# A change to a kernel

A Trainium2 kernel in Tile for eight cores. Each change is traced through the code before it is run; then its result is given, and at the end why.

## The inputs

From the reference program:

~~~python
kernel_name = 'mk_conv_attn_hybrid_d2_conv_nchw256_r4_436eb7'
~~~

The reference program's inputs, by name, type and shape, before any split over the cores:

~~~text
x: bfloat16 [16, 64, 16, 16]
L0_conv_W1: bfloat16 [64, 64]
L0_conv_b1: bfloat16 [64]
L0_conv_Wl: bfloat16 [9, 256, 128]
L0_conv_bl: bfloat16 [9, 128]
L0_conv_Wr: bfloat16 [9, 256, 128]
L0_conv_Wf: bfloat16 [128, 256]
L0_conv_bf: bfloat16 [256]
L0_conv_W2: bfloat16 [64, 64]
L0_conv_b2: bfloat16 [64]
L1_attn_W_in: bfloat16 [64, 256]
L1_attn_b_in: bfloat16 [256]
L1_attn_W_conv: bfloat16 [128, 128]
L1_attn_b_conv: bfloat16 [128]
L1_attn_A_log: bfloat16 [128, 16]
L1_attn_W_bc: bfloat16 [128, 32]
L1_attn_b_bc: bfloat16 [32]
L1_attn_W_dt: bfloat16 [128, 128]
L1_attn_b_dt: bfloat16 [128]
L1_attn_W_out: bfloat16 [128, 64]
L1_attn_b_out: bfloat16 [64]
L1_ffn_Wr: bfloat16 [64, 8]
L1_ffn_br: bfloat16 [8]
L1_ffn_ln_g: bfloat16 [8, 64]
L1_ffn_ln_b: bfloat16 [8, 64]
L1_ffn_W1: bfloat16 [8, 64, 256]
L1_ffn_b1: bfloat16 [8, 256]
L1_ffn_W2: bfloat16 [8, 256, 64]
L1_ffn_b2: bfloat16 [8, 64]
~~~

## The kernel

This version passes the check below.

~~~python
import contextlib
import ml_dtypes
import numpy as np
import concourse.bass as bass
import concourse.tile as tile
from concourse import mybir
F = mybir.ActivationFunctionType
A = mybir.AluOpType
BF = mybir.dt.bfloat16
F32 = mybir.dt.float32
EDGES = [("A", "B"), ("B", "A"), ("A", "C"), ("C", "A"), ("B", "C"), ("C", "B"), ("A", "A"), ("B", "B"), ("C", "C")]
NODES = {"A": (0, 32), "B": (32, 48), "C": (48, 64)}
TYPES = "ABC"
def input_shard_spec():
    return {"x": (("core_a", "core_b", "hbm"), None, None, None)}
def const_tables():
    eye = np.eye(128, dtype=np.float32)
    M = np.zeros((128, 134), np.float32)
    mask = np.zeros((128, 134), np.float32)
    ind9 = np.zeros((128, 128), np.float32)
    for b in range(2):
        M[np.arange(64), 64 * b + np.arange(64)] = 1
        mask[64 * b : 64 * b + 64, 64 * b : 64 * b + 64] = 1
        for ti, t in enumerate(TYPES):
            lo, hi = NODES[t]
            M[lo:hi, 128 + 2 * ti + b] = 1.0 / (hi - lo)
            mask[64 * b : 64 * b + 64, 128 + 2 * ti + b] = 1
            for i, e in enumerate(EDGES):
                if e[1] == t:
                    ind9[i, 64 * b + lo : 64 * b + hi] = 1
    pair = np.kron(np.eye(64), np.full((2, 2), 0.5)).astype(np.float32)
    bd = np.kron(np.eye(2), np.full((64, 64), 1.0 / 64)).astype(np.float32)
    bd0 = np.zeros((128, 128), np.float32)
    bd0[0:64] = 1.0 / 64
    cent = eye - bd
    Ez = np.zeros((128, 248), np.float32)
    Ez[np.arange(128), 120 + np.arange(128) // 16] = 1
    diag8 = np.tile(np.eye(8, dtype=np.float32).reshape(1, 64), (128, 1))
    S = np.zeros((128, 16, 8, 16), np.float32)
    for k in range(128):
        S[k, k // 8, k % 8, :] = 1
    b16 = lambda v: np.ascontiguousarray(v.reshape(128, -1).astype(ml_dtypes.bfloat16))
    raw = lambda v: np.ascontiguousarray(v).view(ml_dtypes.bfloat16)
    t1 = dict(pair=raw(pair), ident=b16(eye), M=b16(M), mask=b16(mask))
    t4 = dict(cent=b16(cent))
    t5 = dict(ind9=b16(ind9))
    t2 = dict(bd=b16(bd), bd0=b16(bd0), Ez=b16(Ez), diag8=b16(diag8))
    t3 = dict(S=b16(S))
    out = []
    for t in (t1, t2, t3, t4, t5):
        pos, cols = {}, 0
        for k, v in t.items():
            pos[k] = (cols, cols + v.shape[1])
            cols += v.shape[1]
        out.append((np.concatenate(list(t.values()), axis=1), pos))
    return out
def kernel(tc, ins, outs):
    nc = tc.nc
    out = outs[0]
    (c1v, c1p), (c2v, c2p), (c3v, c3p), (c4v, _), (c5v, _) = const_tables()
    with (
        tc.sbuf_pool(name="w", bufs=1) as wp,
        tc.sbuf_pool(name="s", bufs=2) as sp,
        tc.sbuf_pool(name="c", bufs=3) as cp,
        tc.sbuf_pool(name="a", bufs=12) as ap_,
        tc.psum_pool(name="big", bufs=3) as pbig,
        tc.psum_pool(name="mm", bufs=2) as pmm,
        tc.psum_pool(name="y", bufs=3) as py,
    ):
        def mm(dt=F32):
            return pmm.tile([128, 512], dt, name="mm")
        def big():
            return pbig.tile([128, 2, 256], F32, name="big")
        def W(shape, name, dt=BF):
            return wp.tile(shape, dt, name=name)
        ordered = contextlib.ExitStack()
        ordered.enter_context(tc.manual_schedule())
        q = nc.sync
        g = nc.gpsimd
        dup = lambda ap, n: ap.unsqueeze(0).broadcast_to([2, *n])
        half = lambda t: t[:]
        x = W([128, 256], "x")
        q.dma_start(out=x[:], in_=ins["x"][:].rearrange("b c h w -> (b c) (h w)"))
        c1 = W(list(c1v.shape), "c1")
        q.dma_start(out=c1[:], in_=nc.inline_tensor(c1v, "const_table_1")[:])
        w1d = W([128, 64], "w1d")
        q.dma_start(out=w1d[:], in_=dup(ins["L0_conv_W1"][:], [64, 64]))
        nc.scalar.preload_act_table_set("natural_log_exp_and_others")
        w1T = W([128, 129], "w1T")
        nc.vector.memset(w1T[64:128, :], 0.0)
        g.dma_start(out=w1T[0:64, 128:129], in_=ins["L0_conv_b1"][:].unsqueeze(1))
        wr = W([128, 9, 2, 128], "wr")
        for t in range(3):
            q.dma_start(out=wr[:, 3 * t : 3 * t + 3], in_=ins["L0_conv_Wr"][3 * t : 3 * t + 3].rearrange("i (p j) h -> p i j h", j=2))
        wl = W([128, 9, 2, 128], "wl")
        for t in range(3):
            q.dma_start(out=wl[:, 3 * t : 3 * t + 3], in_=ins["L0_conv_Wl"][3 * t : 3 * t + 3].rearrange("i (p j) h -> p i j h", j=2))
        w2bd = W([128, 128], "w2bd")
        nc.vector.memset(w2bd[:], 0.0)
        for b in range(2):
            r = slice(64 * b, 64 * b + 64)
            q.dma_start(out=w2bd[r, r], in_=ins["L0_conv_W2"][:])
        cent = W([128, 128], "cent")
        q.dma_start(out=cent[:], in_=nc.inline_tensor(c4v, "const_table_4")[:])
        cent = cent[:]
        wz = W([128, 512], "wz")
        nc.vector.memset(wz[:], 0.0)
        wf = W([128, 256], "wf")
        q.dma_start(out=wf[:], in_=ins["L0_conv_Wf"][:])
        bl = W([9, 128], "bl")
        g.dma_start(out=bl[:], in_=ins["L0_conv_bl"][:])
        ind9 = W([9, 128], "ind9")
        g.dma_start(out=ind9[:], in_=nc.inline_tensor(c5v[0:9], "const_table_5")[:])
        bfr = W([1, 256], "bfr")
        g.dma_start(out=bfr[:], in_=ins["L0_conv_bf"][:].unsqueeze(0))
        b2col = W([128, 1], "b2col")
        g.dma_start(out=b2col[:], in_=dup(ins["L0_conv_b2"][:].unsqueeze(1), [64, 1]))
        ones = W([1, 256], "ones")
        nc.vector.memset(ones[:], 1.0)
        epsb = W([128, 1], "epsb", F32)
        nc.vector.memset(epsb[:], 1e-5)
        vec = W([32, 128], "vec")
        nc.vector.memset(vec[:], 0.0)
        wfu = W([128, 2, 128], "wfu")
        nc.gpsimd.memset(wfu[:], 0.0)
        wing = W([128, 2, 128], "wing")
        nc.vector.memset(wing[:], 0.0)
        R = W([128, 2, 72], "R")
        nc.vector.memset(R[:], 0.0)
        win = W([128, 256], "win")
        q.dma_start(out=win[:], in_=dup(ins["L1_attn_W_in"][:], [64, 256]))
        wconv = W([128, 128], "wconv")
        q.dma_start(out=wconv[:], in_=ins["L1_attn_W_conv"][:])
        c2 = W(list(c2v.shape), "c2")
        q.dma_start(out=c2[:], in_=nc.inline_tensor(c2v, "const_table_2")[:])
        wdt = W([128, 128], "wdt")
        q.dma_start(out=wdt[:], in_=ins["L1_attn_W_dt"][:])
        wbc = W([128, 32], "wbc")
        q.dma_start(out=wbc[:], in_=ins["L1_attn_W_bc"][:])
        lgb = W([16, 64], "lgb")
        q.dma_start(out=lgb[0:8, :], in_=ins["L1_ffn_ln_g"][:])
        q.dma_start(out=lgb[8:16, :], in_=ins["L1_ffn_ln_b"][:])
        w1f = W([64, 8, 256], "w1f")
        q.dma_start(out=w1f[:], in_=ins["L1_ffn_W1"][:].rearrange("e d h -> d e h"))
        b1f = W([8, 256], "b1f")
        q.dma_start(out=b1f[:], in_=ins["L1_ffn_b1"][:])
        wrt = W([64, 8], "wrt")
        q.dma_start(out=wrt[:], in_=ins["L1_ffn_Wr"][:])
        brr = W([1, 8], "brr")
        q.dma_start(out=brr[:], in_=ins["L1_ffn_br"][:].unsqueeze(0))
        wout = W([128, 64], "wout")
        q.dma_start(out=wout[:], in_=ins["L1_attn_W_out"][:])
        woT = W([64, 129], "woT")
        q.dma_start(out=woT[:, 128:129], in_=ins["L1_attn_b_out"][:].unsqueeze(1))
        bo = W([1, 72], "bo")
        q.dma_start(out=bo[:, 0:64], in_=ins["L1_attn_b_out"][:].unsqueeze(0))
        c3 = W(list(c3v.shape), "c3")
        q.dma_start(out=c3[:], in_=nc.inline_tensor(c3v, "const_table_3")[:])
        w2f = W([128, 8, 2, 64], "w2f")
        q.dma_start(out=w2f[:], in_=ins["L1_ffn_W2"][:].rearrange("e (p j) d -> p e j d", j=2))
        b2f = W([8, 64], "b2f")
        q.dma_start(out=b2f[:], in_=ins["L1_ffn_b2"][:])
        g.dma_start(out=vec[0:16, :], in_=ins["L1_attn_A_log"][:].rearrange("(g c) n -> g (c n)", c=8))
        g.dma_start(out=vec[16:18, :], in_=ins["L1_attn_b_in"][:].rearrange("(a b) -> a b", a=2))
        g.dma_start(out=vec[18:19, :], in_=ins["L1_attn_b_conv"][:].unsqueeze(0))
        g.dma_start(out=vec[19:20, :], in_=ins["L1_attn_b_dt"][:].unsqueeze(0))
        g.dma_start(
            out=vec[20:22, :].rearrange("k (c n) -> k c n", n=16),
            in_=ins["L1_attn_b_bc"][:].rearrange("(k n) -> k n", k=2).unsqueeze(1).broadcast_to([2, 8, 16]),
        )
        part1 = lambda k: c1[:, c1p[k][0] : c1p[k][1]]
        part2 = lambda k: c2[:, c2p[k][0] : c2p[k][1]]
        pair = part1("pair").bitcast(F32)
        ident, M, mask = part1("ident"), part1("M"), part1("mask")
        bd, bd0, Ez, diag8 = (part2(k) for k in ("bd", "bd0", "Ez", "diag8"))
        S = c3[:].rearrange("p (g m) -> p g m", g=16)
        junk = py.tile([128, 512], F32, name="yp")
        def warm(n, cols=512):
            for _ in range(n):
                nc.tensor.matmul(junk[:, 0:cols], wz[:, 0:128], wz[:, 0:cols], start=True, stop=True)
        warm(5)
        warm(2, 256)
        warm(1, 128)
        st = W([128, 6], "st", F32)
        nc.vector.bn_stats(st[:], x[:])
        mv = W([128, 2], "mv", F32)
        nc.vector.bn_aggr(mv[:], st[:])
        nc.vector.scalar_tensor_tensor(mv[:, 1:2], mv[:, 0:1], mv[:, 0:1], mv[:, 1:2], A.mult, A.add)
        pw1 = mm(BF)
        pg = mm()
        nc.tensor.matmul(pg[:, 0:2], pair, mv[:], start=True, stop=True)
        nc.tensor.transpose(pw1[0:64, 0:128], w1d[:], ident)
        nc.scalar.copy(w1T[0:64, 0:128], pw1[0:64, 0:128])
        pxc = big()
        pxcv = pxc[:, 0, :]
        warm(2, 256)
        pw1b = big()
        nc.tensor.matmul(pw1b[:, 0, 0:134], w1T[:, 0:128], M, start=True, stop=True)
        pb1 = big()
        nc.tensor.matmul(pb1[0:1, 0, 0:134], w1T[:, 128:129], M, start=True, stop=True)
        po = py.tile([128, 512], F32, name="yp")
        warm(3, 256)
        gm = W([128, 2], "gm", F32)
        nc.vector.tensor_copy(gm[:], pg[:, 0:2])
        gv = W([128, 1], "gv", F32)
        nc.vector.scalar_tensor_tensor(gv[:], gm[:, 0:1], gm[:, 0:1], gm[:, 1:2], A.mult, A.subtract)
        gr = W([128, 1], "gr", F32)
        nc.scalar.activation(gr[:], gv[:], F.Ln, bias=epsb[:], scale=-1.0)
        nc.scalar.activation(gr[:], gr[:], F.Exp, scale=-0.5)
        w1bd = W([128, 134], "w1bd")
        nc.vector.tensor_mul(w1bd[:], pw1b[:, 0, 0:134], mask)
        b1row = W([1, 134], "b1row")
        nc.scalar.copy(b1row[:], pb1[0:1, 0, 0:134])
        xn = W([128, 256], "xn")
        nc.vector.tensor_scalar(xn[:], x[:], gm[:, 0:1], gr[:], A.subtract, A.mult)
        xv = xn[:].rearrange("p (f j) -> p j f", j=2)
        hf = W([128, 2, 134], "hf")
        phs = []
        for j in range(2):
            ph = mm()
            nc.tensor.matmul(ph[:, 0:134], xv[:, j, :], w1bd[:], start=True, stop=False)
            nc.tensor.matmul(ph[:, 0:134], ones[:, 0:128], b1row[:], start=False, stop=True)
            (nc.vector.tensor_copy if j == 0 else nc.scalar.copy)(hf[:, j, :], ph[:, 0:134])
        ov = po[:, 0:128].rearrange("p (b n) -> p b n", b=2)
        nc.tensor.matmul(po[:, 0:128], bl[:], ind9[:], start=True, stop=False)
        pf = big()
        nc.tensor.matmul(pf[:, 0, :], ones[:, 0:128], bfr[:], start=True, stop=False)
        for i, (src, dst) in enumerate(EDGES):
            lo, hi = NODES[dst]
            for j in range(2):
                nc.tensor.matmul(
                    ov[:, :, lo:hi], wr[:, i, j, :],
                    hf[:, j, 0:128].rearrange("p (b n) -> p b n", b=2)[:, :, lo:hi],
                    start=False, stop=False,
                )
        for i, (src, dst) in enumerate(EDGES):
            lo, hi = NODES[dst]
            m = 128 + 2 * TYPES.index(src)
            for j in range(2):
                nc.tensor.matmul(
                    ov[:, :, lo:hi], wl[:, i, j, :],
                    hf[:, j, m : m + 2].unsqueeze(2).broadcast_to([128, 2, hi - lo]),
                    start=False, stop=(i == 8 and j == 1),
                )
        pw2 = mm(BF)
        nc.tensor.transpose(pw2[:, 0:128], w2bd[:], ident)
        w2T = W([128, 128], "w2T")
        nc.vector.tensor_copy(w2T[:], pw2[:, 0:128])
        orl = W([128, 128], "orl")
        nc.scalar.activation(orl[:], po[:, 0:128], F.Relu, scale=1.0 / 3)
        pT2 = mm(BF)
        nc.tensor.transpose(pT2[:, 0:128], win[:, 0:128], ident)
        winT = W([128, 128], "winT")
        nc.vector.tensor_copy(winT[:], pT2[:, 0:128])
        nc.tensor.matmul(pf[:, 0, :], orl[:], wf[:], start=False, stop=True)
        pw2c = mm()
        nc.tensor.matmul(pw2c[:, 0:128], w2T[:], cent, start=True, stop=True)
        w2c = W([128, 128], "w2c")
        nc.scalar.copy(w2c[:], pw2c[:, 0:128])
        of = W([128, 256], "of")
        nc.vector.tensor_copy(of[:], pf[:, 0, :])
        b2bc = b2col[:, 0:1].broadcast_to([128, 256])
        nc.tensor.matmul(pxcv, cent, x[:], start=True, stop=False)
        nc.tensor.matmul(pxcv, cent, b2bc, start=False, stop=False)
        nc.tensor.matmul(pxcv, w2c[:], of[:], start=False, stop=True)
        pT = mm(BF)
        nc.tensor.transpose(pT[:, 0:32], vec[:], ident[0:32, 0:32])
        vt = W([128, 32], "vt", F32)
        binb = W([128, 1], "binb")
        nc.vector.tensor_copy(binb[:], pT[:, 16:17])
        nc.vector.tensor_copy(vt[:], pT[:, 0:32])
        pwf = mm()
        nc.tensor.matmul(pwf[:, 0:128], winT[:], wconv[:], start=True, stop=True)
        nc.tensor.matmul(pwf[:, 128:129], wconv[:], binb[:], start=True, stop=True)
        for b in range(2):
            r = slice(64 * b, 64 * b + 64)
            nc.vector.tensor_copy(wfu[r, b, :], pwf[r, 0:128])
            nc.gpsimd.tensor_copy(wing[r, b, :], win[r, 128:256])
        sq = W([128, 256], "sq")
        nc.scalar.activation(sq[:], pxcv, F.Square)
        aneg = W([128, 16], "aneg", F32)
        nc.scalar.activation(aneg[:], vt[:, 0:16], F.Exp)
        xcb = W([128, 256], "xcb")
        nc.vector.tensor_copy(xcb[:], pxcv)
        bfu = W([128, 2], "bfu", F32)
        nc.vector.tensor_add(bfu[:, 0:1], pwf[:, 128:129], vt[:, 18:19])
        nc.vector.tensor_scalar(bfu[:, 1:2], bfu[:, 0:1], -1.0, None, A.mult)
        warm(1)
        pvv = big()
        nc.tensor.matmul(pvv[:, 0, :], bd0, sq[:], start=True, stop=True)
        warm(2)
        pz0 = big()
        nc.tensor.matmul(pz0[:, 0, :], wfu[:, 0, :], xcb[:], start=True, stop=True)
        lr = W([128, 2, 256], "lr", F32)
        nc.scalar.activation(lr[:, 0, :], pvv[:, 0, :], F.Ln, bias=epsb[:])
        nc.scalar.activation(lr[:, 0, :], lr[:, 0, :], F.Exp, scale=-0.5)
        nc.tensor.matmul(pvv[:, 1, :], bd, sq[:], start=True, stop=True)
        tch = W([128, 256], "tch")
        pt = py.tile([128, 512], F32, name="yp")
        nc.tensor.matmul(pt[:, 0:256], ident, x[:], start=True, stop=False)
        nc.tensor.matmul(pt[:, 0:256], ident, b2bc, start=False, stop=False)
        nc.tensor.matmul(pt[:, 0:256], w2bd[:], of[:], start=False, stop=True)
        warm(2)
        xl = W([128, 256], "xl")
        wbr = W([128, 2, 8, 16], "wbr")
        nc.gpsimd.tensor_copy(wbr[:], wbc[:].rearrange("p (k n) -> p k n", k=2).unsqueeze(2).broadcast_to([128, 2, 8, 16]))
        w1a = W([128, 8, 256], "w1a")
        nc.gpsimd.memset(w1a[64:128], 0.0)
        xas = [W([128, 256], f"xa{b}") for b in range(2)]
        for b in range(2):
            nc.gpsimd.memset(xas[b][64:128, :], 0.0)
            nc.gpsimd.memset(xas[b][64:65, :], 1.0)
        nvt = W([128, 32], "nvt", F32)
        xc = W([128, 2, 256], "xc")
        dt = W([128, 2, 256], "dt")
        u = W([128, 2, 256], "u")
        gate = W([128, 2, 256], "gate")
        bcs = [[W([128, 256], f"bc{b}{k}") for k in range(2)] for b in range(2)]
        uss = [W([128, 16, 256], f"us{b}") for b in range(2)]
        wo = W([128, 72], "wo")
        brb = W([128, 8], "brb", F32)
        lgbT = W([64, 16], "lgbT", F32)
        b30 = W([128, 1], "b30", F32)
        def sigmoid(src, nbias, shape, name):
            e = sp.tile(shape, F32, name=name)
            nc.scalar.activation(e[:], src, F.Exp, bias=nbias, scale=-1.0)
            nc.scalar.activation(e[:], e[:], F.Ln, bias=1.0)
            nc.scalar.activation(e[:], e[:], F.Exp, scale=-1.0)
            return e
        def front_a(b):
            if b == 0:
                z = W([128, 256], "z0", F32)
                nc.vector.tensor_mul(z[:], pz0[:, 0, :], lr[:, 0, :])
            else:
                pz = big()
                nc.tensor.matmul(pz[:, 0, :], wfu[:, b, :], xl[:], start=True, stop=True)
                z = pz[:, 0, :]
            e = sigmoid(z[:] if b == 0 else z, bfu[:, 1:2], [128, 256], "sg")
            yield
            nc.vector.scalar_tensor_tensor(xc[:, b, :], z[:] if b == 0 else z, bfu[:, 0:1], e[:], A.add, A.mult)
        def front_b(b):
            pdt, pbc = big(), big()
            nc.tensor.matmul(pdt[:, 0, :], wdt[:], xc[:, b, :], start=True, stop=True)
            if b == 0:
                pdt2 = py.tile([128, 512], F32, name="yp")
                nc.tensor.matmul(pdt2[:, 0:256], wdt[:], xc[:, b, :], start=True, stop=True)
            for k in range(2):
                nc.tensor.matmul(pbc[:, k, :], wbr[:, k].rearrange("p c n -> p (c n)"), xc[:, b, :], start=True, stop=True)
            e2 = sp.tile([128, 256], F32, name="sp")
            nc.scalar.activation(e2[:], pdt[:, 0, :], F.Exp, bias=vt[:, 19:20])
            nc.scalar.activation(e2[:], e2[:], F.Ln, bias=1.0)
            m30 = sp.tile([128, 256], F32, name="m30")
            if b == 0:
                for k in range(2):
                    nc.scalar.activation(bcs[b][k][:], pbc[:, k, :], F.Identity, bias=vt[:, 20 + k : 21 + k])
                nc.scalar.copy(tch[:], pt[:, 0:256])
                nc.vector.tensor_scalar(m30[:], pdt2[:, 0:256], vt[:, 19:20], 30.0, A.add, A.max)
                nc.vector.memset(dt[:, b, 0:1], 1e30)
                nc.vector.tensor_tensor(dt[:, b, 1:256], e2[:, 1:256], m30[:, 1:256], A.min)
                nc.vector.scalar_tensor_tensor(u[:, b, 0:1], e2[:, 0:1], m30[:, 0:1], xc[:, b, 0:1], A.min, A.mult)
                nc.vector.tensor_mul(u[:, b, 1:256], dt[:, b, 1:256], xc[:, b, 1:256])
            else:
                nc.scalar.activation(m30[:], pdt[:, 0, :], F.Relu, bias=b30[:])
                for k in range(2):
                    nc.scalar.activation(bcs[b][k][:], pbc[:, k, :], F.Identity, bias=vt[:, 20 + k : 21 + k])
                yield
                nc.vector.scalar_tensor_tensor(dt[:, b, :], m30[:], 30.0, e2[:], A.add, A.min)
                yield
                nc.vector.tensor_mul(u[:, b, :], dt[:, b, :], xc[:, b, :])
            for gi in range(4 if b == 0 else 0, 16):
                nc.sync.dma_start(out=uss[b][:, gi, :], in_=u[8 * gi : 8 * gi + 8, b, :].unsqueeze(1).broadcast_to([8, 16, 256]))
            if b == 1:
                yield
                nc.vector.memset(dt[:, b, 0:1], 1e30)
        def gates_a():
            pgt = big()
            for b in range(2):
                nc.tensor.matmul(pgt[:, b, :], wing[:, b, :], xl[:], start=True, stop=True)
            e = sigmoid(pgt[:], nvt[:, 17:18], [128, 2, 256], "sgg")
            yield
            nc.vector.scalar_tensor_tensor(gate[:], pgt[:], vt[:, 17:18], e[:], A.add, A.mult)
        def prep_a():
            pl = mm(BF)
            nc.tensor.transpose(pl[0:64, 0:16], lgb[:], ident[0:16, 0:16])
            nc.vector.tensor_scalar(lgbT[:, 0:8], pl[0:64, 0:8], (1.0 + 1e-5) ** -0.5, None, A.mult)
            nc.vector.tensor_copy(lgbT[:, 8:16], pl[0:64, 8:16])
            nc.vector.tensor_scalar(nvt[:], vt[:], -1.0, None, A.mult)
            nc.vector.tensor_scalar(aneg[:], aneg[:], -1.0, None, A.mult)
            nc.vector.tensor_scalar(b30[:], vt[:, 19:20], -30.0, None, A.add)
        def prep_w1(es):
            for e in es:
                nc.vector.tensor_scalar(w1a[0:64, e, :], w1f[:, e, :], lgbT[:, e : e + 1], None, A.mult)
        def prep_b():
            zb = W([64, 8, 8], "zb")
            nc.gpsimd.tensor_mul(zb[:], diag8[0:64, :].rearrange("p (e k) -> p e k", e=8), lgbT[:, 8:16].unsqueeze(2).broadcast_to([64, 8, 8]))
            pr = mm()
            c64 = cent[0:64, 0:64]
            nc.tensor.matmul(pr[0:64, 0:8], c64, wrt[:], start=True, stop=True)
            nc.tensor.matmul(pr[64:128, 0:8], c64, wrt[:], start=True, stop=True)
            nc.tensor.matmul(pr[:, 8:16], ones[:, 0:128], brr[:], start=True, stop=True)
            pwT = mm(BF)
            nc.tensor.transpose(pwT[0:64, 0:128], wout[:], ident)
            nc.scalar.copy(R[0:64, 0, 64:72], pr[0:64, 0:8])
            nc.scalar.copy(R[64:128, 1, 64:72], pr[64:128, 0:8])
            nc.scalar.copy(brb[:], pr[:, 8:16])
            nc.scalar.copy(woT[:, 0:128], pwT[0:64, 0:128])
            yield
            pbb = mm()
            nc.tensor.matmul(pbb[0:8, 0:256], ident[0:8, 0:8], b1f[:], start=True, stop=False)
            for e in range(8):
                nc.tensor.matmul(pbb[0:8, 0:256], zb[:, e, :], w1f[:, e, :], start=False, stop=(e == 7))
            b1e = W([8, 256], "b1e")
            nc.scalar.copy(b1e[:], pbb[0:8, 0:256])
            nc.sync.dma_start(out=w1a[64:65, :, :], in_=b1e[:])
            yield
            pwo = mm()
            nc.tensor.matmul(pwo[:, 0:8], woT[:, 0:128], R[0:64, 0, 64:72], start=True, stop=True)
            nc.tensor.matmul(pwo[0:1, 8:16], woT[:, 128:129], R[0:64, 0, 64:72], start=True, stop=True)
            nc.scalar.copy(wo[:, 64:72], pwo[:, 0:8])
            nc.scalar.copy(bo[:, 64:72], pwo[0:1, 8:16])
            yield
        mines = [W([128, 256], f"mine{b}") for b in range(2)]
        nc.gpsimd.tensor_copy(R[0:64, 0, 0:64], ident[0:64, 0:64])
        nc.gpsimd.tensor_copy(R[64:128, 1, 0:64], ident[64:128, 64:128])
        nc.gpsimd.tensor_copy(wo[:, 0:64], wout[:])
        yps, a_, bb_ = {}, {}, {}
        fl = lambda t: t[:].rearrange("p k t -> p (k t)")
        four = lambda t: fl(t).rearrange("p (g t) -> p g t", g=4)
        POOL_BB = (3, 6, 8, 12, 14)
        a1 = W([128, 2, 16, 128], "a1", F32)
        h1 = W([128, 16, 128], "h1")
        tss = [slice(128 * i, 128 * i + 128) for i in range(2)]
        def split(s):
            return (s - 8) // 4, 4 * (s % 4)
        def decay(s):
            b, c = divmod(s, 8)
            pa = big()
            for k in (0, 1, 0, 1) if s > 1 else (0, 1):
                nc.tensor.matmul(pa[:, k, :], S[:, 2 * c + k, :], dt[:, b, :], start=True, stop=True)
            if b == 0:
                a_[s] = ap_.tile([128, 2, 256], F32, name="a")
            for k in range(2):
                gi = 2 * c + k
                sc = aneg[:, gi : gi + 1]
                if b == 0:
                    nc.scalar.activation(a_[s][:, k, :], pa[:, k, :], F.Exp, scale=sc)
                else:
                    nc.scalar.activation(a1[:, :, gi, :], pa[:, k, :].rearrange("p (h t) -> p h t", h=2), F.Exp, scale=sc)
        def drive(s):
            b, c = divmod(s, 8)
            bb = cp.tile([128, 2, 256], BF, name="bb", bufs=6)
            eng = nc.gpsimd if s in POOL_BB else nc.vector
            if s < 2:
                brep = bcs[b][0][:].unsqueeze(1).broadcast_to([128, 2, 256])
                pu = mm()[:].rearrange("p (k t) -> p k t", k=2)
                for k in range(2):
                    nc.tensor.matmul(pu[:, k, :], S[:, 2 * c + k, :], u[:, b, :], start=True, stop=True)
                for k in (0, 1) if s == 0 else (slice(0, 2),):
                    nc.vector.tensor_mul(bb[:, k], pu[:, k], brep[:, k])
            elif b == 0:
                brep = bcs[b][0][:].unsqueeze(1).broadcast_to([128, 2, 256])
                eng.tensor_mul(bb[:], uss[b][:, 2 * c : 2 * c + 2, :], brep)
            else:
                h, g0 = split(s)
                brep = bcs[b][0][:, tss[h]].unsqueeze(1).broadcast_to([128, 4, 128])
                eng.tensor_mul(four(bb), uss[b][:, g0 : g0 + 4, tss[h]], brep)
            bb_[s] = bb
        hs = {}
        def scan(s):
            bb = fl(bb_.pop(s))
            op = nc.vector.tensor_tensor_scan
            if s < 8:
                h = cp.tile([128, 2, 256], BF, name="h")
                a = fl(a_.pop(s))
                for r in (slice(0, 256), slice(256, 512)) if s == 0 else (slice(0, 512),):
                    op(fl(h)[:, r], a[:, r], bb[:, r], 0.0, A.mult, A.add)
                hs[s] = h[:]
                return
            half, g0 = split(s)
            if half == 0:
                h = h1[:, g0 : g0 + 4, :]
                op(h.rearrange("p g t -> p (g t)"), a1[:, 0, g0 : g0 + 4, :].rearrange("p g t -> p (g t)"), bb, 0.0, A.mult, A.add)
                hs[s] = h
            else:
                h = cp.tile([128, 2, 256], BF, name="h")
                for k in range(4):
                    op(fl(h)[:, tss4[k]], a1[:, 1, g0 + k, :], bb[:, tss4[k]], h1[:, g0 + k, 127:128], A.mult, A.add)
                hs[s] = four(h)
        tss4 = [slice(128 * i, 128 * i + 128) for i in range(4)]
        hcs = {}
        def read(s):
            b, c = divmod(s, 8)
            hc = cp.tile([128, 2, 256], BF, name="hc", bufs=6)
            eng = nc.vector if s == 15 else nc.gpsimd
            if b == 0:
                eng.tensor_mul(hc[:], hs.pop(s), bcs[b][1][:].unsqueeze(1).broadcast_to([128, 2, 256]))
            else:
                h, g0 = split(s)
                eng.tensor_mul(four(hc), hs.pop(s), bcs[b][1][:, tss[h]].unsqueeze(1).broadcast_to([128, 4, 128]))
            hcs[s] = hc
        def gather(s):
            hc = hcs.pop(s)
            if s < 8:
                key, g0, n, w = 0, 2 * s, 2, 256
                src = hc[:]
            else:
                h, g0 = split(s)
                key, n, w, src = 1 + h, 4, 128, four(hc)
            if g0 == 0:
                yps[key] = py.tile([128, 512], F32, name="yp")
            for k in range(n):
                gi = g0 + k
                nc.tensor.matmul(yps[key][:, 0:w], Ez[:, 120 - 8 * gi : 248 - 8 * gi], src[:, k, :], start=(gi == 0), stop=(gi == 15))
        eps = 1e-5
        eps2 = W([128, 1], "eps2", F32)
        nc.gpsimd.memset(eps2[:], eps * eps / (1.0 + eps))
        mh = W([128, 2], "mh", F32)
        nc.gpsimd.memset(mh[:], -0.5)
        epk = W([128, 2], "epk", F32)
        nc.gpsimd.memset(epk[:, 0:1], eps * eps / (1.0 + eps))
        nc.gpsimd.memset(epk[:, 1:2], eps)
        def warm2(n):
            for _ in range(n):
                t = big()
                nc.tensor.matmul(t[:].rearrange("p k t -> p (k t)"), wz[:, 0:128], wz[:], start=True, stop=True)
        b8 = lambda t: t.unsqueeze(2).broadcast_to([128, 2, 8])
        class Ffn:
            def __init__(self, b):
                self.b, self.r = b, slice(64 * b, 64 * b + 64)
                self.phs, self.hes, self.pyes, self.pes = {}, {}, {}, {}
            def head(self):
                self.p2 = mm()[:, 0:144].rearrange("p (i d) -> p i d", i=2)
                for i in range(2):
                    nc.tensor.matmul(self.p2[:, i, :], tch[:, tss[i]], R[:, self.b, :], start=(i == 0), stop=False)
                    nc.tensor.matmul(self.p2[:, i, :], ones[:, 0:128], bo[:], start=False, stop=False)
            def tokens(self):
                yg = sp.tile([128, 256], BF, name="yg")
                nc.vector.tensor_mul(yg[:], yps[self.b][:, 0:256], gate[:, self.b, :])
                for i in range(2):
                    nc.tensor.matmul(self.p2[:, i, :], yg[:, tss[i]], wo[:], start=False, stop=(i == 1))
            def stats(self):
                s6 = sp.tile([128, 2, 6], F32, name="s6")
                self.mv2 = sp.tile([128, 2, 2], F32, name="mv2")
                for i in range(2):
                    nc.vector.bn_stats(s6[:, i, :], self.p2[:, i, 0:64])
                for i in range(2):
                    nc.vector.bn_aggr(self.mv2[:, i, :], s6[:, i, :])
                self.rs = sp.tile([128, 2, 2], F32, name="rs")
                var = self.mv2[:, :, 1]
                if self.b == 0:
                    nc.scalar.activation(self.rs[:, 0, :], var, F.Ln, bias=eps2[:])
                    nc.scalar.activation(self.rs[:, 1, :], var, F.Ln, bias=epsb[:])
                    nc.scalar.activation(self.rs[:], self.rs[:], F.Exp, scale=-0.5)
                    nc.scalar.preload_act_table_set("gelu_and_others")
                else:
                    vv = sp.tile([128, 2, 2], F32, name="vv")
                    nc.vector.tensor_tensor(vv[:], var.unsqueeze(1).broadcast_to([128, 2, 2]), epk[:].unsqueeze(2).broadcast_to([128, 2, 2]), A.add)
                    for k in range(2):
                        nc.gpsimd.tensor_tensor(self.rs[:, k, :], vv[:, k, :], mh[:], A.pow)
            def norm(self):
                xt = sp.tile([128, 2, 64], BF, name="xt")
                px = pbig.tile([128, 1024], BF, name="big")
                mv2, rs, p2 = self.mv2, self.rs, self.p2
                xa = xas[self.b]
                if self.b == 0:
                    nmr = sp.tile([128, 2], F32, name="nmr")
                    nc.vector.scalar_tensor_tensor(nmr[:], mv2[:, :, 0], -1.0, rs[:, 0, :], A.mult, A.mult)
                for i in range(2):
                    if self.b == 0:
                        nc.scalar.activation(xt[:, i, :], p2[:, i, 0:64], F.Identity, bias=nmr[:, i : i + 1], scale=rs[:, 0, i : i + 1])
                    else:
                        nc.vector.tensor_scalar(xt[:, i, :], p2[:, i, 0:64], mv2[:, i, 0:1], rs[:, 0, i : i + 1], A.subtract, A.mult)
                    nc.tensor.transpose(px[0:64, tss[i]], xt[:, i, :], ident)
                self.tb = sp.tile([128, 2, 64], BF, name="tb")
                nc.scalar.copy(self.tb[:], p2[:, :, 0:64])
                if self.b == 0:
                    nc.scalar.copy(xa[0:64, :], px[0:64, 0:256])
                else:
                    nc.vector.tensor_copy(xa[0:64, :], px[0:64, 0:256])
            def route(self):
                self.lg = sp.tile([128, 2, 8], F32, name="lg")
                self.m8 = sp.tile([128, 2, 8], F32, name="m8")
                for i in range(2):
                    nc.vector.scalar_tensor_tensor(self.lg[:, i, :], self.p2[:, i, 64:72], self.rs[:, 1, i : i + 1], brb[:], A.mult, A.add)
                for i in range(2):
                    nc.vector.max(self.m8[:, i, :], self.lg[:, i, :])
                self.df = sp.tile([128, 2], F32, name="df")
                nc.vector.tensor_sub(self.df[:], self.m8[:, :, 0], self.m8[:, :, 1])
                self.wt = sp.tile([128, 2, 8], F32, name="wt")
                self.wa = sp.tile([128, 2, 8], F32, name="wa")
                nc.vector.tensor_tensor(self.wa[:], self.lg[:], b8(self.m8[:, :, 1]), A.is_ge)
                nc.vector.tensor_tensor(self.wt[:], self.lg[:], b8(self.m8[:, :, 0]), A.is_ge)
            def tanh(self):
                self.th = sp.tile([128, 2], F32, name="th")
                nc.scalar.activation(self.th[:], self.df[:], F.Tanh, scale=0.5)
            def w2(self):
                self.w2s = sp.tile([128, 2], F32, name="w2s")
                nc.scalar.activation(self.w2s[:], self.th[:], F.Copy, bias=0.5, scale=-0.5)
            def weights(self):
                wt, wa = self.wt, self.wa
                self.wtb = wtb = sp.tile([128, 2, 8], BF, name="wtb")
                self.wT = sp.tile([8, 256], BF, name="wT")
                nc.vector.tensor_mul(wa[:], wa[:], b8(self.w2s[:]))
                nc.vector.tensor_mul(wt[:], wt[:], b8(self.th[:]))
                nc.vector.tensor_add(wtb[:], wt[:], wa[:])
                nc.vector.tensor_add(wt[:], wt[:], wa[:])
            def weights_t(self):
                pwt = pbig.tile([128, 1024], BF, name="big") if self.b == 0 else pmm.tile([128, 1024], BF, name="mm")
                for i in range(2):
                    nc.tensor.transpose(pwt[0:8, tss[i]], self.wtb[:, i, :], ident)
                (nc.scalar.copy if self.b == 0 else nc.vector.tensor_copy)(self.wT[:], pwt[0:8, 0:256])
            def hidden(self, e):
                self.phs[e] = big()
                for j in (0, 1, 0, 1) if self.b == 0 and e < 4 else (0, 1):
                    nc.tensor.matmul(self.phs[e][:, j, :], w1a[:, e, :].rearrange("p (f j) -> p j f", j=2)[:, j, :], xas[self.b][:], start=True, stop=True)
            def residual(self):
                self.pfin = mm()
                for i in range(2):
                    nc.tensor.matmul(self.pfin[self.r, tss[i]], self.tb[:, i, :], ident, start=(i == 0), stop=False)
            def gelu(self, e):
                self.hes[e] = cp.tile([128, 2, 256], BF, name="he", bufs=6)
                nc.scalar.activation(self.hes[e][:], self.phs.pop(e)[:], F.Gelu)
            def down(self, es, k):
                y = self.pyes[k] = py.tile([128, 2, 2, 64], F32, name="yp")
                for n, e in enumerate(es):
                    he = self.hes.pop(e)
                    for i in range(2):
                        for j in range(2):
                            nc.tensor.matmul(y[:, i, n, :], he[:, j, tss[i]], w2f[:, e, j, :], start=(n == 0 and i == 0 and j == 0), stop=(e == es[-1] and i == 1 and j == 1))
                    yield
            def weigh(self, es, k):
                n, e = len(es), es[0]
                self.pes[k] = cp.tile([128, 2, 2, 64], BF, name="pe", bufs=5)
                nc.vector.tensor_mul(self.pes[k][:, :, 0:n, :], self.pyes.pop(k)[:, :, 0:n, :], self.wt[:, :, e : e + n].unsqueeze(3).broadcast_to([128, 2, n, 64]))
            def total(self, es, k, last=False):
                pe = self.pes.pop(k)
                for i in range(2):
                    for m in range(len(es)):
                        nc.tensor.matmul(self.pfin[self.r, tss[i]], pe[:, i, m, :], ident, start=False, stop=(last and i == 1 and m == len(es) - 1))
            def bias(self):
                nc.tensor.matmul(self.pfin[self.r, 0:256], b2f[:], self.wT[:], start=False, stop=False)
            def done(self):
                (nc.vector.tensor_copy if self.b == 0 else nc.scalar.copy)(mines[self.b][self.r, :], self.pfin[self.r, 0:256])
        class Half:
            def __init__(self, h):
                self.h, self.t = h, tss[h]
                self.phs, self.hes, self.pyes, self.pes = {}, {}, {}, {}
            def tokens(self):
                if self.h == 0:
                    sh["p2"] = mm()
                p2 = self.p2 = sh["p2"][:, 72 * self.h : 72 * self.h + 72]
                nc.tensor.matmul(p2, tch[:, self.t], R[:, 1, :], start=True, stop=False)
                nc.tensor.matmul(p2, ones[:, 0:128], bo[:], start=False, stop=False)
                yg = sp.tile([128, 128], BF, name="ygh")
                nc.vector.tensor_mul(yg[:], yps[1 + self.h][:, 0:128], gate[:, 1, self.t])
                nc.tensor.matmul(p2, yg[:], wo[:], start=False, stop=True)
            def stats(self):
                s6 = sp.tile([128, 6], F32, name="s6h")
                self.mv2 = sp.tile([128, 2], F32, name="mv2h")
                nc.vector.bn_stats(s6[:], self.p2[:, 0:64])
                nc.vector.bn_aggr(self.mv2[:], s6[:])
                self.rs = sp.tile([128, 2], F32, name="rsh")
                vv = sp.tile([128, 2], F32, name="vvh")
                nc.vector.tensor_tensor(vv[:], self.mv2[:, 1:2].broadcast_to([128, 2]), epk[:], A.add)
                nc.gpsimd.tensor_tensor(self.rs[:], vv[:], mh[:], A.pow)
            def norm(self):
                xt = sp.tile([128, 64], BF, name="xth")
                px = pbig.tile([128, 1024], BF, name="big")
                nc.vector.tensor_scalar(xt[:], self.p2[:, 0:64], self.mv2[:, 0:1], self.rs[:, 0:1], A.subtract, A.mult)
                nc.tensor.transpose(px[0:64, 0:128], xt[:], ident)
                (nc.scalar.copy if self.h == 0 else nc.vector.tensor_copy)(xas[1][0:64, self.t], px[0:64, 0:128])
            def keep(self):
                self.tb = sp.tile([128, 64], BF, name="tbh")
                nc.scalar.copy(self.tb[:], self.p2[:, 0:64])
            def route(self):
                lg = sp.tile([128, 8], F32, name="lgh")
                m8 = sp.tile([128, 8], F32, name="m8h")
                nc.vector.scalar_tensor_tensor(lg[:], self.p2[:, 64:72], self.rs[:, 1:2], brb[:], A.mult, A.add)
                nc.vector.max(m8[:], lg[:])
                self.df = sp.tile([128, 1], F32, name="dfh")
                nc.vector.tensor_sub(self.df[:], m8[:, 0:1], m8[:, 1:2])
                self.wt = sp.tile([128, 8], F32, name="wth")
                self.wa = sp.tile([128, 8], F32, name="wah")
                nc.vector.tensor_scalar(self.wa[:], lg[:], m8[:, 1:2], None, A.is_ge)
                nc.vector.tensor_scalar(self.wt[:], lg[:], m8[:, 0:1], None, A.is_ge)
            def tanh(self):
                self.th = sp.tile([128, 1], F32, name="thh")
                nc.scalar.activation(self.th[:], self.df[:], F.Tanh, scale=0.5)
            def weights(self):
                w2s = sp.tile([128, 1], F32, name="w2h")
                nc.vector.tensor_scalar(w2s[:], self.th[:], -0.5, 0.5, A.mult, A.add)
                nc.vector.tensor_scalar(self.wa[:], self.wa[:], w2s[:], None, A.mult)
                nc.vector.scalar_tensor_tensor(self.wt[:], self.wt[:], self.th[:], self.wa[:], A.mult, A.add)
                self.wtb = sp.tile([128, 8], BF, name="wtbh")
                nc.vector.tensor_copy(self.wtb[:], self.wt[:])
            def hidden(self, p):
                t = self.phs[p] = big()
                for n in range(2):
                    for j in range(2):
                        nc.tensor.matmul(t[:, n, tss[j]], w1a[:, 2 * p + n, :].rearrange("p (f j) -> p j f", j=2)[:, j, :], xas[1][:, self.t], start=True, stop=True)
            def gelu(self, p):
                self.hes[p] = cp.tile([128, 2, 256], BF, name="he", bufs=6)
                nc.scalar.activation(self.hes[p][:], self.phs.pop(p)[:], F.Gelu)
            def down(self, ps, p):
                if p == ps[0]:
                    self.pyes[ps] = py.tile([128, 8, 64], F32, name="yp")
                y, he = self.pyes[ps], self.hes.pop(p)
                for n in range(2):
                    for j in range(2):
                        nc.tensor.matmul(y[:, 2 * (p - ps[0]) + n, :], he[:, n, tss[j]], w2f[:, 2 * p + n, j, :], start=(p == ps[0] and n == 0 and j == 0), stop=(p == ps[-1] and n == 1 and j == 1))
            def weigh(self, ps):
                n, e = 2 * len(ps), 2 * ps[0]
                self.pes[ps] = cp.tile([128, 4, 64], BF, name="peh", bufs=5)
                nc.vector.tensor_mul(self.pes[ps][:, 0:n, :], self.pyes.pop(ps)[:, 0:n, :], self.wt[:, e : e + n].unsqueeze(2).broadcast_to([128, n, 64]))
            def residual(self):
                if self.h == 0:
                    sh["pfin"] = mm()
                nc.tensor.matmul(sh["pfin"][64:128, self.t], self.tb[:], ident, start=(self.h == 0), stop=False)
            def total(self, ps, last=False):
                pe = self.pes.pop(ps)
                n = 2 * len(ps)
                for m in range(n):
                    nc.tensor.matmul(sh["pfin"][64:128, self.t], pe[:, m, :], ident, start=False, stop=(last and m == n - 1))
        sh = {}
        def bias1(halves):
            pwt = pmm.tile([128, 1024], BF, name="mm")
            for f in halves:
                nc.tensor.transpose(pwt[0:8, f.t], f.wtb[:], ident)
            wT = sp.tile([8, 256], BF, name="wT")
            nc.vector.tensor_copy(wT[:], pwt[0:8, 0:256])
            nc.tensor.matmul(sh["pfin"][64:128, 0:256], b2f[:], wT[:], start=False, stop=False)
        def finish(gn):
            for _ in gn:
                pass
        fa = [front_a(0), front_a(1)]
        fb = [front_b(0), front_b(1)]
        ga, pb = gates_a(), prep_b()
        next(fa[0])
        prep_a()
        nc.scalar.activation(lr[:, 1, :], pvv[:, 1, :], F.Ln, bias=epsb[:])
        nc.scalar.activation(lr[:, 1, :], lr[:, 1, :], F.Exp, scale=-0.5)
        nc.gpsimd.tensor_mul(xl[:], xcb[:], lr[:, 1, :])
        next(pb)
        warm(4)
        prep_w1(range(0, 3))
        finish(fa[0])
        prep_w1(range(3, 8))
        finish(fb[0])
        warm(2)
        decay(0)
        drive(0)
        decay(1)
        next(fa[1])
        warm(2)
        scan(0)
        drive(1)
        decay(2)
        f0, fh = Ffn(0), [Half(0), Half(1)]
        p, q_ = fh
        def fill(s):
            if s == 0:
                next(pb)
                decay(3)
                next(pb)
            elif s == 1:
                finish(fa[1])
                decay(4)
            elif s == 2:
                next(fb[1])
                decay(5)
            elif s == 3:
                decay(6)
                next(fb[1])
            elif s == 4:
                finish(fb[1])
                decay(7)
                next(ga)
            elif s == 5:
                decay(8)
            elif s == 6:
                decay(9)
                decay(10)
                finish(ga)
            elif s in (7, 8):
                decay(2 * s - 3)
                decay(2 * s - 2)
            elif s == 9:
                decay(15)
                f0.head()
                f0.tokens()
            elif s == 10:
                f0.route()
                warm2(6)
                f0.norm()
                f0.hidden(0)
                f0.hidden(1)
                f0.residual()
                f0.gelu(0)
                f0.tanh()
                f0.w2()
                f0.hidden(2)
            elif s == 11:
                f0.gelu(1)
                f0.hidden(3)
                d0 = f0.down((0, 1), 0)
                next(d0)
                next(d0)
                f0.gelu(2)
                f0.hidden(4)
                f0.gelu(3)
                f0.hidden(5)
            elif s == 12:
                d0 = f0.down((2, 3), 1)
                next(d0)
                next(d0)
                f0.gelu(4)
                f0.hidden(6)
                f0.gelu(5)
                f0.hidden(7)
                f0.gelu(6)
                f0.gelu(7)
        for s in range(16):
            if s:
                if s in (9, 10, 11):
                    drive(s)
                if 2 < s + 1 < 16 and s + 1 not in POOL_BB and s + 1 not in (9, 10, 11):
                    drive(s + 1)
                if s == 4:
                    next(fb[1])
                if s == 10:
                    f0.stats()
                if s == 15:
                    p.stats()
                scan(s)
            else:
                drive(2)
            if s + 2 in POOL_BB:
                drive(s + 2)
            read(s)
            if s == 14:
                p.tokens()
            if s >= 9:
                gather(s - 2)
            fill(s)
            if 2 <= s < 9:
                gather(s - 2)
            if s == 9:
                warm2(2)
        gather(14)
        gather(15)
        f0.weights()
        pairs = [(0, 1), (2, 3), (4, 5), (6, 7)]
        p.norm()
        p.keep()
        q_.tokens()
        p.hidden(0)
        p.hidden(1)
        p.gelu(0)
        f0.weigh(pairs[0], 0)
        f0.weights_t()
        p.gelu(1)
        finish(f0.down(pairs[2], 2))
        q_.stats()
        f0.total(pairs[0], 0)
        p.hidden(2)
        p.gelu(2)
        p.route()
        p.tanh()
        q_.norm()
        p.hidden(3)
        p.gelu(3)
        q_.hidden(0)
        q_.keep()
        f0.weigh(pairs[1], 1)
        finish(f0.down(pairs[3], 3))
        f0.total(pairs[1], 1)
        f0.bias()
        q_.hidden(1)
        q_.gelu(0)
        f0.weigh(pairs[2], 2)
        q_.route()
        q_.tanh()
        f0.weigh(pairs[3], 3)
        f0.total(pairs[2], 2)
        q_.hidden(2)
        q_.gelu(1)
        p.weights()
        q_.weights()
        f0.total(pairs[3], 3, True)
        f0.done()
        L, H, H2, H3 = (0, 1), (2, 3), (2,), (3,)
        p.residual()
        p.down(L, 0)
        p.down(L, 1)
        q_.residual()
        q_.hidden(3)
        q_.gelu(2)
        p.weigh(L)
        p.down(H, 2)
        p.down(H, 3)
        bias1(fh)
        q_.gelu(3)
        p.weigh(H)
        p.total(L)
        q_.down(L, 0)
        q_.down(L, 1)
        p.total(H)
        q_.weigh(L)
        q_.down(H2, 2)
        q_.total(L)
        q_.weigh(H2)
        q_.down(H3, 3)
        q_.total(H2)
        q_.weigh(H3)
        q_.total(H3, True)
        nc.scalar.copy(mines[1][64:128, :], sh["pfin"][64:128, 0:256])
        ordered.close()
        every = [W([128, 8, 256], f"every{b}") for b in range(2)]
        ov = out[:].rearrange("(r b) c h w -> b c r (h w)", r=8)
        for b in range(2):
            r = slice(64 * b, 64 * b + 64)
            with tc.collective(replica_groups=[list(range(8))], shared_outs=[every[b][r]], sems=1) as cc:
                (recv,) = cc.sems
                inc = cc.remote_dma_broadcast_einops(every[b][r], mines[b][r, :], remote_sem=recv, repeat="R p f -> S p R f")
                cc.wait_inc(recv, inc, acquire=[every[b][r]])
            nc.sync.dma_start(out=ov[b], in_=every[b][r])
~~~

## The check

Each version is built for the chip and then run in the instruction-level simulator with its race detector on. The run must end, and the outputs must be finite and agree with the reference within bounds. A version can fail by a data race, a semaphore race, a deadlock, NaN or inf, wrong values, a read of memory that it has not written, or a refusal by the build. The simulator fills memory that was never written with NaN and refuses most reads of bytes that still belong to an earlier tile. Tile gives a tile its slot at its first write; tiles of one tag take their slots in the order in which the code first writes them, while other ready work may be reordered; a deadlock over slots is found when the kernel is built. The race detector takes semaphore waits and drains, with what follows from them, as order. Queue order serves between TensorE's matmuls and transposes, except in the row-tile case below; on another engine it does not order a compute instruction's write after an earlier compute instruction's read, whatever the distance. It also counts as data races, when nothing orders them, two engines on one PSUM bank and 32-partition quadrant, reads included; two matmuls from different row tiles of one tiling mode into one bank and quadrant; and two Pool instructions in which different Q7 cores both read or both write the same 16 partitions, the cores being counted from each operand's start partition. A wait on an engine's compute instruction covers its earlier compute instructions. Most reads of SBUF or PSUM bytes last written under another tensor's name are refused, padding included.

## Change 1, to the kernel above

~~~diff
--- before.py
+++ after.py
@@ -426,9 +426,11 @@
         yps, a_, bb_ = {}, {}, {}
         fl = lambda t: t[:].rearrange("p k t -> p (k t)")
         four = lambda t: fl(t).rearrange("p (g t) -> p g t", g=4)
-        POOL_BB = (3, 6, 8, 12, 14)
+        POOL_BB = (3, 6, 8, 11, 14)
         a1 = W([128, 2, 16, 128], "a1", F32)
         h1 = W([128, 16, 128], "h1")
+        a0 = W([128, 16], "a0", F32)
+        cy = W([128, 16], "cy", F32)
         tss = [slice(128 * i, 128 * i + 128) for i in range(2)]
         def split(s):
             return (s - 8) // 4, 4 * (s % 4)
@@ -477,16 +479,18 @@
                 hs[s] = h[:]
                 return
             half, g0 = split(s)
-            if half == 0:
-                h = h1[:, g0 : g0 + 4, :]
-                op(h.rearrange("p g t -> p (g t)"), a1[:, 0, g0 : g0 + 4, :].rearrange("p g t -> p (g t)"), bb, 0.0, A.mult, A.add)
-                hs[s] = h
-            else:
-                h = cp.tile([128, 2, 256], BF, name="h")
-                for k in range(4):
-                    op(fl(h)[:, tss4[k]], a1[:, 1, g0 + k, :], bb[:, tss4[k]], h1[:, g0 + k, 127:128], A.mult, A.add)
-                hs[s] = four(h)
-        tss4 = [slice(128 * i, 128 * i + 128) for i in range(4)]
+            h = h1[:, g0 : g0 + 4, :] if half == 0 else four(cp.tile([128, 2, 256], BF, name="h"))
+            op(h.rearrange("p g t -> p (g t)"), a1[:, half, g0 : g0 + 4, :].rearrange("p g t -> p (g t)"), bb, 0.0, A.mult, A.add)
+            hs[s] = h
+        def carry_a():
+            nc.gpsimd.tensor_copy(a0[:], a1[:, 1, :, 0])
+            nc.gpsimd.memset(a1[:, 1, :, 0], 0.0)
+        def carry_b(lo, hi):
+            nc.vector.tensor_mul(cy[:, lo:hi], a0[:, lo:hi], h1[:, lo:hi, 127])
+        def carry_c(s):
+            h, g0 = split(s)
+            c0 = four(bb_[s])[:, :, 0]
+            nc.vector.tensor_add(c0, c0, cy[:, g0 : g0 + 4])
         hcs = {}
         def read(s):
             b, c = divmod(s, 8)
@@ -788,7 +792,7 @@
                 decay(15)
                 f0.head()
                 f0.tokens()
-            elif s == 10:
+            elif s == 11:
                 f0.route()
                 warm2(6)
                 f0.norm()
@@ -799,7 +803,7 @@
                 f0.tanh()
                 f0.w2()
                 f0.hidden(2)
-            elif s == 11:
+            elif s == 12:
                 f0.gelu(1)
                 f0.hidden(3)
                 d0 = f0.down((0, 1), 0)
@@ -809,7 +813,7 @@
                 f0.hidden(4)
                 f0.gelu(3)
                 f0.hidden(5)
-            elif s == 12:
+            elif s == 13:
                 d0 = f0.down((2, 3), 1)
                 next(d0)
                 next(d0)
@@ -819,22 +823,30 @@
                 f0.hidden(7)
                 f0.gelu(6)
                 f0.gelu(7)
+        ahead = {8: (12,), 9: (9, 13), 10: (10,), 12: (15,)}
         for s in range(16):
+            if 0 < s < 8 and 2 < s + 1 < 8 and s + 1 not in POOL_BB:
+                drive(s + 1)
+            for k in ahead.get(s, ()):
+                drive(k)
+            if s == 0:
+                drive(2)
+            elif s == 4:
+                next(fb[1])
+            elif s == 10:
+                carry_a()
+            elif 12 <= s:
+                carry_c(s)
+                if s == 12:
+                    carry_b(12, 16)
+            if s == 15:
+                p.stats()
             if s:
-                if s in (9, 10, 11):
-                    drive(s)
-                if 2 < s + 1 < 16 and s + 1 not in POOL_BB and s + 1 not in (9, 10, 11):
-                    drive(s + 1)
-                if s == 4:
-                    next(fb[1])
-                if s == 10:
-                    f0.stats()
-                if s == 15:
-                    p.stats()
                 scan(s)
-            else:
-                drive(2)
-            if s + 2 in POOL_BB:
+            if s == 10:
+                carry_b(0, 12)
+                f0.stats()
+            if s + 2 in POOL_BB and s != 9:
                 drive(s + 2)
             read(s)
             if s == 14:
@@ -846,6 +858,8 @@
                 gather(s - 2)
             if s == 9:
                 warm2(2)
+            if s == 9:
+                drive(11)
         gather(14)
         gather(15)
         f0.weights()
~~~

### Trace

1. The hunks in order.
   - H1: `POOL_BB` becomes (3, 6, 8, 11, 14). New fp32 tiles `a0` and `cy`, [128,16], in the bufs=1 pool `w` (64 bytes a partition each).
   - H2: `scan` uses one instruction for either half. `tss4` and the four-scan chain go. `carry_a` (Pool, on `a1` and `a0`), `carry_b` (DVE, `cy` from `a0` and `h1`) and `carry_c` (DVE, in place on `bb`) are new.
   - H3 to H5: the Ffn(0) groups in `fill` move from s=10, 11, 12 to 11, 12, 13. These touch tags `big`, `mm`, `yp`, `he`.
   - H6: an `ahead` table and a reordered loop for drives, carries, scan and stats (tag `bb`, bufs=6).
   - H7: `drive(11)` runs at the end of trip 9.

2. Is each `bb` driven exactly once, before its use? By hand: 0 and 1 precede the loop; s=0 drives 2; s=1 drives 3 (Pool); s=3 drives 4; s=4 drives 5, then 6 (Pool); s=6 drives 7, then 8 (Pool); s=7 drives none, since `s + 1 < 8` is false and 9 is not in `POOL_BB`. Then s=8 drives 12; s=9 drives 9 and 13, skips the `s + 2` drive by `s != 9`, and drives 11 at its end; s=10 drives 10; s=12 drives 15, then 14 after its scan. All sixteen appear once, each before its scan.

3. Can the new order of `bb` first writes deadlock over six slots? The order is 0..8, 12, 9, 13, 11, 10, 15, 14. Taken as a ring, 12 follows 3, 9 follows 4, 13 follows 5, 11 follows 6, 10 follows 7, 15 follows 8, and 14 follows 12.
   - The tight one is the last. Tile 8 is freed by `scan(8)`, well before trip 12.
   - Tile 12 is freed by `scan(12)`, and `drive(14)` stands after `scan(s)` in trip 12. At `drive(15)` the live tiles are 12, 13 and 15 only.
   - No slot waits on a later instruction.

4. Are the b=1 drive inputs there by trip 6? `uss[1]` comes from the DMAs in `front_b(1)`. Its advances are fill(2), fill(3), the `elif s == 4` branch and `finish(fb[1])` in fill(4), the same four points as before. At s=4 the `elif` is not shadowed, because only `s == 0` stands above it. `bcs[1]` was written earlier in the same generator.

5. Does `carry_a` see all of `a1[:, 1, :, 0]` written? `decay(8..10)` run in fills 5 and 6, 11 and 12 in fill 7, 13 and 14 in fill 8, and 15 in fill 9. Each writes groups 2c and 2c+1 in both halves, so groups 0..15 exist at trip 10. The copy precedes `nc.gpsimd.memset(a1[:, 1, :, 0], 0.0)` on the same bytes, a write after a read on Pool. Both are traced accesses to one tile, for which Tile emits the waits. No later decay overwrites the zeros. Both operands start at partition 0, so each Q7 core keeps its own 16 partitions, as the Trainium skill's GPSIMD page assigns them.

6. Is `h1` written before each `carry_b`? `carry_b(0, 12)` stands after `scan(10)`. Scans 8, 9 and 10 wrote groups 0..3, 4..7 and 8..11. `carry_b(12, 16)` stands in trip 12, after `scan(11)` wrote 12..15. The suspicious order is `carry_c(12)` before `carry_b(12, 16)`. `split(12)` gives (1, 0), so it reads `cy[:, 0:4]`, written in trip 10. Trips 13 and 14 read 4:8 and 8:12; trip 15 reads 12:16, written in trip 12. No unwritten byte of `cy` is read.

7. Is the single scan equal to the old four?
   - Half 1, group g: a at t=0 is zero, so h[0] = b[0] + a0·h1[127]. The old chain gave a[0]·h1[127] + b[0], and later steps match.
   - The carry from the preceding group is multiplied by zero, and that state is finite.
   - Half 0 resets because `nc.vector.memset(dt[:, b, 0:1], 1e30)` makes the exponential zero, as before.
   - The only numeric change is one bf16 rounding of the first element of each 128-run. The states and `bb` are already bf16, so this does not look outside bounds.

8. Shapes and legality. `four(bb_[s])[:, :, 0]` is [128,4] bf16 with a step of 128; `cy[:, g0 : g0 + 4]` is [128,4] fp32. The add names identical input and output addresses. `h1[:, lo:hi, 127]` and `a0[:, lo:hi]` agree at 12 and at 4 columns. All are in SBUF with start partition 0, so VectorE's different-quadrant hang has no subject. `four(cp.tile(...))` yields [128,4,128], and its rearrangement merges contiguous dims. `hs[s]` keeps a four-group view, which `read` multiplies into `four(hc)`. `tss4` has no remaining user.

9. Does `carry_c` race with a Pool drive or the scan? For s=14 the bytes come from Pool's `drive(14)`, and for 12, 13 and 15 from DVE. The Trainium skill's VectorE page warns that the drain alone does not make a same-engine read after write safe. The add followed by `scan(s)` therefore needs a wait. The accesses go through the tile `bb`, and Tile inserts that wait from its access history. `bb_[s]` is indexed there, so the entry survives for `bb_.pop(s)`.

10. Do the moved Ffn groups change slot order?
    - `yp`: `yps[1]` at s=10, pyes 0 at fill(12), pyes 1 at fill(13), `yps[2]` at gather(12) in s=14. The fourth needs `yps[1]` free. `p.tokens()` reads it just before that gather, after gather(11) in trip 13. That closes.
    - `mm`: Ffn p2 at fill(9), pfin at fill(11), `sh["p2"]` at s=14. p2's last readers, `route` and `norm`, are in fill(11).
    - `he`: gelu 0..3 by fill(12), 0 and 1 freed there, 2 and 3 freed in fill(13) before 4..7. Two more from `p` make six, with pairs[2] freed before the next.
    - `big`: the internal sequence is unchanged, and decay uses have ended by fill(9).

11. Does `f0.stats()` still stand between its inputs and `route`? It follows `f0.tokens()` (fill 9) and precedes fill(11). The table preload to gelu follows the last decay Exp. `p.stats()` at s=15 follows `p.tokens()` at s=14.

12. Is there a cycle between queues? `carry_b(0, 12)` on DVE waits on Pool's `carry_a`, which waits on ScalarE's `decay(15)`. That decay waits on TensorE and on `big` slots released by earlier ScalarE work. Every wait points backwards in program order, so no cycle forms.

13. Weighing. No fault was found. The riskiest new access is the in-place zeroing of `a1[:, 1, :, 0]`, made after all decays because `decay(15)` is in fill(9) and `carry_a` opens trip 10. Next is the `bb` slot of 14, closed because at most 12, 13 and 15 are live beside it. The remaining doubt lies in dependency tracking of strided views and in the bf16 carry. The forecast is a pass.

Verdict before the run: it passes the check (chance of passing: 88 in 100).

### Result

The version passed the check.

## Why change 1 passed

A near version read memory that it had not written, or went out of bounds:

~~~text
concourse.bass_interp.WorkerFailure: Worker process crashed during simulation: 1 (exit code 1), 2 (exit code 1), 3 (exit code 1), 4 (exit code 1), 5 (exit code 1), 6 (exit code 1), 7 (exit code 1), 8 (exit code 1)
Worker 1 raised RuntimeError: Attempt to read data for sbuf tensor a0_387 (id: 88) accessed memory that's uninitialized
(The other workers' errors are in this exception's `raised`, and on stderr.)
~~~

From that version to this one:

~~~diff
--- before.py
+++ after.py
@@ -486,7 +486,6 @@
             nc.gpsimd.tensor_copy(a0[:], a1[:, 1, :, 0])
             nc.gpsimd.memset(a1[:, 1, :, 0], 0.0)
-        def carry_b(s):
-            h, g0 = split(s)
-            nc.vector.tensor_mul(cy[:, g0 : g0 + 4], a0[:, g0 : g0 + 4], h1[:, g0 : g0 + 4, 127])
+        def carry_b(lo, hi):
+            nc.vector.tensor_mul(cy[:, lo:hi], a0[:, lo:hi], h1[:, lo:hi, 127])
         def carry_c(s):
             h, g0 = split(s)
@@ -840,12 +839,11 @@
                 carry_c(s)
                 if s == 12:
-                    carry_b(15)
+                    carry_b(12, 16)
             if s == 15:
                 p.stats()
             if s:
                 scan(s)
-            if 8 <= s < 11:
-                carry_b(s + 4)
             if s == 10:
+                carry_b(0, 12)
                 f0.stats()
             if s + 2 in POOL_BB and s != 9:
~~~

The easiest place to break was the first read of `a0`. Its only writer is `nc.gpsimd.tensor_copy(a0[:], a1[:, 1, :, 0])` in `carry_a`, called at `elif s == 10:`. It cannot come before `decay(15)`, which runs in fill(9), without missing groups.

`carry_b(0, 12)` stands after `scan(10)` in trip 10, so `a0` is written and `h1` groups 0 to 11 exist. `carry_b(12, 16)` follows in trip 12, after `scan(11)`. Each `cy` range precedes the `carry_c` that reads it.

The near version had `if 8 <= s < 11:` with `carry_b(s + 4)`. Trip 8 then called `carry_b(12)`, which reads `a0[:, 0:4]`, and trip 9 called `carry_b(13)`, which reads `a0[:, 4:8]`, both ahead of `carry_a`. Its message names `a0_387` as uninitialized. The read in trip 8 is the likely one, since the message prints no instruction. `carry_b(15)` became `carry_b(12, 16)` with the same columns, so that edit is not the cause.

The deciding rule is the check's refusal to read unwritten memory. Tile orders a read after a write that the code has already issued; it cannot supply a write that the code places later.

On a chip. No chip run of this version is shown, and a pass in the simulator leaves that open.

The trace in hindsight. Step 12 decided it with "`carry_b(0, 12)` on DVE waits on Pool's `carry_a`", using the completeness of `a1` from step 5. Step 6 asked only about `h1` and `cy` and never put the question for `a0`, the tile the near version failed on; step 13 also ranked other accesses above it.

One wording is false: step 13's "`carry_a` opens trip 10". `drive(10)` from `ahead` comes first; the order after `decay(15)` still holds. The drive order, slot ring, fill trips and column ranges recount correctly.

The pass settles, for the simulator, step 13's doubts over strided-view tracking and the bf16 carry.

To carry over. When a carry is split into a save, a product and an add placed in different loop trips, list the trip of each tile's only write against the trip of its first read, for every operand of each new instruction.
